# A change to a kernel

A Trainium2 kernel in raw Bass. Each change is traced through the code before it is run; then its result is given, and at the end why.

## The inputs

From the reference program:

~~~python
kernel_name = 'mk_vit_tower_d1_tok_img1024_r4_26cbeb'
~~~

The reference program's inputs, by name, type and shape:

~~~text
x: float32 [32, 3, 112, 112]
L0_tok_W: float32 [256, 768]
L0_tok_b: float32 [256]
L0_attn_w_attn: float32 [256, 768]
L0_attn_w_proj: float32 [256, 256]
L0_attn_lambda_q1: float32 [8]
L0_attn_lambda_q2: float32 [8]
L0_attn_lambda_k1: float32 [8]
L0_attn_lambda_k2: float32 [8]
L0_attn_gamma: float32 [16]
L0_ffn_Wg: float32 [16, 256]
L0_ffn_We_gate: float32 [16, 128, 256]
L0_ffn_We_up: float32 [16, 128, 256]
L0_ffn_We_down: float32 [16, 256, 128]
L0_ffn_Ws_gate: float32 [512, 256]
L0_ffn_Ws_up: float32 [512, 256]
L0_ffn_Ws_down: float32 [256, 512]
L0_ffn_Wsg: float32 [1, 256]
~~~

## The kernel

This version passes the check below. Parts that the changes do not touch are left out, as marked.

~~~python
from contextlib import ExitStack
import concourse.bass as bass
from concourse import mybir
F32 = mybir.dt.float32
F32R = mybir.dt.float32r
BF16 = mybir.dt.bfloat16
I32 = mybir.dt.int32
U32 = mybir.dt.uint32
ALU = mybir.AluOpType
ACT = mybir.ActivationFunctionType
AX = mybir.AxisListType
IMAGES, S, D, PIX = 32, 49, 256, 768
TOK = IMAGES * S
TT = 2 * S
NT = TOK // TT
WTP = 3
KP = PIX // 128
KD = D // 128
HP = 8
VW = 34
VN = 64
SLOT = 64
PARTS = 6
QPART = (0, 0, 1, 1, 0, 2)
KPART = (0, 1, 0, 1, 2, 0)
CHUNK = 4 * S
NCHUNK = TOK // CHUNK
E, TOPK, HID, SH_HID = 16, 2, 128, 512
BLK = 128
BX = 8
NBLK = (TOK * TOPK + E * (BLK - 1)) // BLK
ROW = D + 1
PADROW = 1 << 20
SH = 8 * S
NSH = TOK // SH
SB = SH_HID // 128
EGU = E * KD * 2 * HID
WE = EGU + E * D
SGU = SB * KD * 2 * HID
WSH = SGU + SB * D
STG = 1024
YG = 2
EPS = 1e-5
LAMBDA_INIT = 0.8 - 0.6
BIG = -1e30
C_ID = 0
C_UP = C_ID + 128
C_ONE = C_UP + 128
C_SEL = C_ONE + 128
C_MASK = C_SEL + 128
C_RESET = C_MASK + S
C_IOTA = C_RESET + E * NT
C_BLK = C_IOTA + E
C_TOK = C_BLK + NBLK
C_END = C_TOK + TOPK * NT
# ... lines 56 to 70 left out
def build(nc, xt, wt, tb, wa, wp, gam, lam, wg, we, wsh, cst, out):
    ctx = ExitStack()
    with ctx:
        V, A, T, G, SP = nc.vector, nc.scalar, nc.tensor, nc.gpsimd, nc.sync
        def sem(name):
            return ctx.enter_context(nc.semaphore(name))
        def bc(ap, shape):
            return ap.broadcast_to(shape)
        slots_x = nc.dram_tensor("slots_x", (NBLK * BLK, ROW), F32, kind="Internal").ap()
        picked = nc.dram_tensor("picked", (TOPK * TOK, D), F32, kind="Internal").ap()
        floor = (nc.sbuf_base + 31) // 32 * 32
        ceiling = nc.sbuf_usable_end // 32 * 32
        class Zone:
            def __init__(self, start, end):
                self.at, self.end = start, end
            def take(self, name, shape, dt=F32):
                size = 2 if dt == BF16 else 4
                for n in shape[1:]:
                    size *= n
                t = nc.alloc_sbuf_tensor_at(name, shape, dt, offset=self.at)
                self.at += (size + 31) // 32 * 32
                assert self.at <= self.end, (name, self.at - self.end)
                return t
# ... lines 94 to 107 left out
        woff = keep("woff", [1, NBLK // BX + 1, 2 * BX], I32)
        one_bf = keep("one_bf", [128, 128], BF16)
        up_bf = keep("up_bf", [128, 128], BF16)
        shared = Zone(kept.at, ceiling)
# ... lines 112 to 165 left out
        PT = [ea(f"PT{n}", [TT, 4, 128]) for n in range(2)]
        rz = ea("rz", [128, 2, 8])
        on = ea("on", [128, 2, 8, 16])
# ... lines 169 to 190 left out
        h2T = ea("h2T", [128, KD, TT])
        late = Zone(shared.at, ceiling)
        la = late.take
        we_h = la("we_h", [128, EGU], F32R)
        we_raw = Zone(late.at, ceiling).take("we_raw", [128, EGU])
        we_l = la("we_l", [128, EGU], F32R)
        we_d = la("we_d", [128, E * D])
        sgl = la("sgl", [128, SH])
        hs = la("hs", [128, SH])
        hs_h = [la(f"hs_h{n}", [128, SB, SH], F32R) for n in range(2)]
# ... lines 201 to 216 left out
        eid = ma("eid", [1, NBLK // BX, BX])
# ... lines 218 to 221 left out
        ez1 = ma("ez1", [TT, NT])
        bx = [la(f"bx{n}", [BLK, ROW]) for n in range(BX)]
        ba = Zone(kept.at, shared.at).take
        bxT_h = [ba(f"bxT_h{n}", [128, KD, BLK], F32R) for n in range(4)]
        bxT_l = [ba(f"bxT_l{n}", [128, KD, BLK], F32R) for n in range(4)]
        bsg = [ba(f"bsg{n}", [BLK, HID]) for n in range(2)]
        bh = [ba(f"bh{n}", [BLK, HID]) for n in range(2)]
        bhT = [ba(f"bhT{n}", [HID, BLK]) for n in range(2)]
        by = [ba(f"by{n}", [BLK, D]) for n in range(4)]
        yt = [ba(f"yt{n}", [TT, TOPK, YG, D]) for n in range(NT // YG)]
        bank = [ctx.enter_context(nc.psum_tensor(f"bank{n}", [128, 512], F32)) for n in range(4)]
        pair = ctx.enter_context(nc.psum_tensor("pair", [128, 2, 512], F32))
        bank += [pair[:, n, :] for n in range(2)]
        bank += [ctx.enter_context(nc.psum_tensor(f"bank{n}", [128, 512], F32)) for n in (6, 7)]
# ... lines 236 to 243 left out
        padded, ids_made = sem("padded"), sem("ids_made")
# ... lines 245 to 256 left out
        scored, maxed, centred, turned, exped, weighed = (
            sem(n) for n in ("scored", "maxed", "centred", "turned", "exped", "weighed"))
# ... lines 259 to 271 left out
        gate_diff, slots_known, eids_known, weights_known, routing = (
            sem(n) for n in ("gate_diff", "slots_known", "eids_known", "weights_known", "routing"))
        chosen = sem("chosen")
        counted, e_exp = sem("counted"), sem("e_exp")
        scattered, ids_moved = sem("scattered"), sem("ids_moved")
        wsh_in, we_in = sem("wsh_in"), [sem(f"we_in{n}") for n in range(WE // STG)]
        wsh_hi, wsh_lo, w_hi, w_lo = (sem(n) for n in ("wsh_hi", "wsh_lo", "w_hi", "w_lo"))
        sh_g, sh_u, sh_silu, sh_h, sh_hi, sh_lo, sh_y, sh_acc = (
            sem(n) for n in ("sh_g", "sh_u", "sh_silu", "sh_h", "sh_hi", "sh_lo", "sh_y", "sh_acc"))
        bx_in = [sem(f"bx_in{n}") for n in range(BX)]
        b_turned, b_hi, b_lo, b_gu, b_silu, b_h, b_hturned, b_hT, b_y, b_ykept = (
            sem("b_" + n) for n in ("turned", "hi", "lo", "gu", "silu", "h", "hturned", "hT", "y", "ykept"))
        by_out = [sem(f"by_out{n}") for n in range(4)]
        y_in = [sem(f"y_in{n}") for n in range(NT // YG)]
        part_sum, fin_done, fin_out = sem("part_sum"), sem("fin_done"), sem("fin_out")
        def need(eng, s, value):
            if isinstance(value, int) and value <= 0:
                return
            eng.wait_ge(s, value)
        NW, NG, NS = WE // STG, EGU // STG, WSH // STG
        DOWN_LAG = 5
        NU = NSH * SB
        assert NU == NT and NG * 2 == NU
        def pipeline(eng, steps, count, mod, lead, lag, peel, begin=None):
            def turn(b, q):
                if begin and q == 0:
                    begin(b)
                for ahead, step in steps:
                    if isinstance(b, int) and not 0 <= b + ahead < count:
                        continue
                    step(b + ahead, (q + ahead) % mod)
            for b in range(-lead, peel):
                turn(b, b % mod)
            with eng.Fori(peel // mod, count // mod - 1) as t:
                for q in range(mod):
                    turn(mod * t + q, q)
            for b in range(count - mod, count + lag):
                turn(b, b % mod)
        def embedding(eng, steps):
            pipeline(eng, steps, NT, 2, 1, 3, 4)
        def blocks(eng, steps, begin=None):
            pipeline(eng, steps, NBLK, BX, 2, 2, BX, begin)
        def shared_expert(eng, gate_up, down, split=None):
            for u in range(NU + DOWN_LAG):
                if u < NU:
                    gate_up(u // SB, u % SB, u)
                    if split and u % 2 == 0:
                        split(u // 2)
                if u >= DOWN_LAG:
                    down(u - DOWN_LAG)
        POSTS = (("N", -3),), (("A", -2),), (("P", -2),), (("n", -2), ("G", -3), ("R", -1)), \
            (("N", -2),), (("A", -1),), (("P", -1),), (("n", -1), ("G", -2), ("R", 0))
        LAST_POSTS = (("N", -3),), (("A", -2),), (("P", -2),), (("R", -1), ("n", -2), ("G", -3)), \
            (("N", -2), ("A", -1)), (("P", -1),), (("n", -1), ("G", -2)), (("N", -1), ("G", -1))
        def attention(eng, *steps):
            def half(c, k, cc, last):
                for kind, *lag, step in steps:
                    if kind == "half":
# ... lines 330 to 342 left out
            def chunk(c, cc):
                for k in range(8):
                    half(c, k, cc, isinstance(c, int) and c >= NCHUNK - 1)
# ... lines 346 to 354 left out
        def _(sp):
            def row(value):
                return value if isinstance(value, int) else sp.snap(value)
            def load_x(i, b):
                r = row(i * 128)
                need(sp, x_lo, i - 1)
                need(sp, x_hi, i - 1)
                sp.dma_start(xr[b][:].rearrange("p k t -> p (k t)"), xt[bass.ds(r, 128), :]).then_inc(x_in[b], 16)
# ... lines 363 to 379 left out
            def load_vx(n, c):
                tile = row(2 * c + n // 2)
                free = row(8 * c - 6 + 2 * n)
                sp.wait_ge(v_kept, NT)
                need(sp, weighed, free)
                r = 49 * (n % 2)
                for j in range(2):
                    sp.dma_start(vx[n][49 * j:49 * j + 49, j, 0:HP * VW],
                                 vst[r:r + 49, bass.ds(tile, 1), :, :].rearrange("p a b c -> p (a b c)")).then_inc(vx_in[n], 16)
# ... lines 389 to 402 left out
            for n in range(4):
                load_vx(n, 0)
            def chunk(c, cc, last=False):
                if not last:
                    stack(c + 1, 1 - cc)
                for p in range(2):
                    if not last:
                        load_vx(2 * p, c + 1)
                        load_vx(2 * p + 1, c + 1)
# ... lines 412 to 419 left out
            sp.wait_ge(h2T_lo, NT)
            sp.wait_ge(padded, 16 * NT // 2)
            for n in range(NW):
                to = we_raw[:, n * STG:(n + 1) * STG] if n < NG else we_d[:, (n - NG) * STG:(n - NG + 1) * STG]
                sp.dma_start(to, we[:, n * STG:(n + 1) * STG]).then_inc(we_in[n], 16)
            def load_block(b):
                if b >= BX:
                    sp.wait_ge(by_out[b % 4], 16 * ((b - BX) // 4 + 1))
                sp.dma_start(bx[b % BX][:], slots_x[b * BLK:(b + 1) * BLK, :]).then_inc(bx_in[b % BX], 16)
            sp.wait_ge(eids_known, 3)
            sp.wait_ge(weights_known, 2)
            sp.wait_ge(scattered, 16 * TOPK * NT)
            for b in range(NBLK):
                load_block(b)
            for q in range(4):
                sp.wait_ge(by_out[q], 16 * NBLK // 4)
            for g in range(NT // YG):
                for k in range(TOPK):
                    row0 = k * TOK + g * YG * TT
                    sp.dma_start(yt[g][:, k], picked[row0:row0 + YG * TT, :].rearrange("(t p) d -> p t d", t=YG)).then_inc(y_in[g], 16)
            for g in range(NT // YG):
                sp.wait_ge(fin_done, YG * (g + 1))
                sp.dma_start(out[g * YG * TT:(g + 1) * YG * TT, :].rearrange("(t p) d -> p t d", t=YG),
                             h[:, g * YG:(g + 1) * YG, :]).then_inc(fin_out, 16)
            sp.wait_ge(fin_out, 16 * NT // YG)
        @block.gpsimd
        def _(pool):
            def split_lo(i, b):
                pool.wait_ge(x_hi, i + 1)
                need(pool, embedded, i - 1)
                G.tensor_tensor(x_l[b][:], xr[b][:], x_h[b][:].bitcast(F32), ALU.subtract).then_inc(x_lo, 1)
            split_lo(0, 0)
            split_lo(1, 1)
# ... lines 453 to 455 left out
            G.memset(pad[:, 0:D], 0.0).then_inc(pool_init, 1)
            G.memset(pad[:].bitcast(U32)[:, D:ROW], PADROW).then_inc(pool_init, 1)
            G.memset(three[:], 3.0).then_inc(pool_init, 1)
            G.memset(woff[:], 0).then_inc(pool_init, 1)
# ... lines 460 to 481 left out
            def norm_pair(t):
                G.dma_start(padx[bass.ds(t, 1)].rearrange("a p r d -> (a p) r d"), pad[:].unsqueeze(1).broadcast_to([128, 5, ROW])).then_inc(padded, 16)
                norm_tile(2 * t, 0)
                norm_tile(2 * t + 1, 1)
            for n in range(NS):
                pool.wait_ge(wsh_hi, n + 1)
                cols = slice(n * STG, (n + 1) * STG)
                G.tensor_tensor(wsh_l[:, cols], wsh_raw[:, cols], wsh_h[:, cols].bitcast(F32), ALU.subtract).then_inc(wsh_lo, 1)
            norm_pair(0)
            with pool.Fori(1, NT // 2) as t:
                norm_pair(t)
            pool.wait_ge(slots_known, 1)
            pool.wait_ge(padded, 16 * NT // 2)
            pool.wait_ge(ids_made, 2)
            for k in range(TOPK):
                if k == 1:
                    pool.wait_ge(scattered, 16 * NT)
                    G.tensor_copy(hn2x[:].bitcast(U32)[:, :, D], ids[:, 1, :]).then_inc(ids_moved, 1)
                    pool.wait_ge(ids_moved, 1)
                for i in range(NT):
                    G.indirect_dma_start(out=slots_x, out_offset=bass.IndirectOffsetOnAxis(ap=slot_u[:, k, i:i + 1], axis=0),
                                         in_=hn2x[:, i, :], in_offset=None).then_inc(scattered, 16)
            for b in range(NBLK):
                pool.wait_ge(b_ykept, b + 1)
                pool.wait_ge(bx_in[b % BX], 16 * (b // BX + 1))
                G.indirect_dma_start(out=picked, out_offset=bass.IndirectOffsetOnAxis(ap=bx[b % BX][:].bitcast(U32)[:, D:ROW], axis=0),
                                     in_=by[b % 4][:], in_offset=None, bounds_check=TOPK * TOK - 1, oob_is_err=False).then_inc(by_out[b % 4], 16)
        @block.scalar
        def _(act):
            A.preload_act_table_set("natural_log_exp_and_others")
            for n in range(WTP):
                k = slice(n * KP // WTP, (n + 1) * KP // WTP)
                if n == 0:
                    act.wait_ge(x_in[0], 16)
                    A.activation(x_h[0][:], xr[0][:], ACT.Copy).then_inc(x_hi, 1)
                act.wait_ge(wt_in[n], 16)
                A.activation(wt_h[:, k], wraw[:].rearrange("p (k n) -> p k n", k=KP)[:, k], ACT.Copy).then_inc(wt_hi, 1)
            def split_x(i, b):
                if isinstance(i, int) and i == 0:
                    return
                act.wait_ge(x_in[b], 8 * i + 16 - 8 * b)
                need(act, embedded, i - 1)
                A.activation(x_h[b][:], xr[b][:], ACT.Copy).then_inc(x_hi, 1)
            def split_wa(i, b):
                if isinstance(i, int) and i == 2:
                    act.wait_ge(wa_in, 16)
                    A.activation(wa_h[:], war[:], ACT.Copy).then_inc(wa_hi, 1)
            def guess(i, b):
                act.wait_ge(h_var, i + 1)
                A.activation(ln1[b][:], ve1[b][:], ACT.Ln).then_inc(h_ln, 1)
                act.wait_ge(h_ln, i + 1)
                need(act, h_newton, 3 * i - 3)
                A.activation(y1[b][:], ln1[b][:], ACT.Exp, scale=-0.5).then_inc(h_guess, 1)
            def keep_hT(i, b):
                act.wait_ge(hn_turned, i + 1)
                A.activation(hT_h[:, :, bass.ds(i * TT, TT)],
                             bank[4 + b][:, 0:KD * TT].rearrange("p (k t) -> p k t", k=KD), ACT.Copy).then_inc(hT_hi, 1)
            def part_0(c, m, cc):
                act.wait_ge(qk_made, 4 * c + m + 1)
                need(act, stacked[1 - cc], 192 * (c + cc))
                A.activation(parts[:, m, 0, :], bank[6 + m % 2][:, 0:CHUNK], ACT.Copy,
                             scale=0.125 if m < 2 else 1.0).then_inc(part0, 1)
            def part_1(c, m, cc):
                act.wait_ge(rest1, 4 * c + m + 1)
                A.activation(parts[:, m, 1, :], rest[m % 2][:], ACT.Copy).then_inc(part1, 1)
            def first_qk(m):
                def step(i, b):
                    if isinstance(i, int) and i == NT - 1:
                        for n in (m, m + 1):
                            part_0(0, n, 0)
                            part_1(0, n, 0)
                return step
# ... lines 554 to 566 left out
            def exp_half(c, k, cc):
                u, b = 8 * c + k, k % 2
                act.wait_ge(turned, u + 1)
                need(act, weighed, u - 1)
                A.activation(PT[b][:].rearrange("p a t -> p (a t)"), bank[2 + b][0:TT, :], ACT.Exp).then_inc(exped, 1)
            def post(what, tile, b, c, k):
# ... lines 573 to 589 left out
                elif what == "N":
                    act.wait_ge(hn2_turned, tile + 1)
                    need(act, h2T_lo, tile)
                    need(act, gated, tile)
                    A.activation(h2T[:].rearrange("p k t -> p (k t)"), bank[6 + b][:, 0:KD * TT], ACT.Copy).then_inc(h2T_done, 1)
                    A.activation(hn2x[:, bass.ds(tile, 1), 0:D].rearrange("p a n -> p (a n)"), hn2w[b][:], ACT.Copy).then_inc(hn2_kept, 1)
                    act.wait_ge(h2T_done, tile + 1)
                    A.activation(hn2T_h[:, :, bass.ds(tile * TT, TT)], h2T[:], ACT.Copy).then_inc(h2T_hi, 1)
                elif what == "G":
                    act.wait_ge(gated, tile + 1)
                    A.activation(logits[:, bass.ds(tile, 1), :].rearrange("p a n -> p (a n)"),
                                 bank[7 - b][0:TT, 0:E + 1], ACT.Copy).then_inc(logit_done, 1)
            attention(act, ("qk", 0, part_0), ("half", 1, exp_half), ("qk", 0, part_1), ("post", post))
            act.wait_ge(gate_diff, 1)
            A.activation(ed[:], dl[:], ACT.Exp).then_inc(e_exp, 1)
            A.activation(ez[:], logits[:, :, E], ACT.Exp, scale=-1.0).then_inc(e_exp, 1)
            def split_expert(n):
                act.wait_ge(we_in[n], 16)
                A.activation(we_h[:, n * STG:(n + 1) * STG], we_raw[:, n * STG:(n + 1) * STG], ACT.Copy).then_inc(w_hi, 1)
            def shared_gate_up(c, b, u):
                act.wait_ge(sh_g, u + 1)
                need(act, sh_h, u)
                A.activation(sgl[:], bank[(2 * b) % 4][:, 0:SH], ACT.Silu).then_inc(sh_silu, 1)
                act.wait_ge(sh_h, u + 1)
                need(act, sh_y, 4 * (c - 1))
                A.activation(hs_h[c % 2][:, b, :], hs[:], ACT.Copy).then_inc(sh_hi, 1)
            shared_expert(act, shared_gate_up, lambda t: None, split_expert)
            def block_hi(b, q):
                act.wait_ge(b_turned, b + 1)
                need(act, b_gu, b - 3)
                A.activation(bxT_h[q % 4][:].rearrange("p k t -> p (k t)"), bank[q % 2][:, 0:D], ACT.Copy).then_inc(b_hi, 1)
            def block_silu(b, q):
                par = q % 2
                act.wait_ge(b_gu, b + 1)
                need(act, b_h, b - 1)
                A.activation(bsg[par][:], bank[2 + par][:, 0:HID], ACT.Silu).then_inc(b_silu, 1)
            def block_hT(b, q):
                par = q % 2
                act.wait_ge(b_hturned, b + 1)
                need(act, b_y, b - 1)
                A.activation(bhT[par][:], bank[4 + par][:, 0:BLK], ACT.Copy).then_inc(b_hT, 1)
            blocks(act, [(2, block_hi), (0, block_silu), (-1, block_hT)])
        @block.vector
        def _(dve):
            for n in range(WTP):
                k = slice(n * KP // WTP, (n + 1) * KP // WTP)
                dve.wait_ge(wt_hi, n + 1)
                V.tensor_tensor(wt_l[:, k], wraw[:].rearrange("p (k n) -> p k n", k=KP)[:, k],
                                wt_h[:, k].bitcast(F32), ALU.subtract).then_inc(wt_lo, 1)
            dve.wait_ge(small_in, 64)
            def h_of(i):
                return h[:, bass.ds(i, 1), :].rearrange("p a n -> p (a n)")
            def embed_out(i, b):
                dve.wait_ge(embedded, i + 1)
                V.tensor_tensor(h_of(i), bank[6 + b][0:TT, 0:D], bias[:], ALU.add).then_inc(h_done, 1)
            def stats(i, b):
                dve.wait_ge(small_in, 64)
                dve.wait_ge(h_done, i + 1)
                V.bn_stats(st1[b][:], h_of(i)).then_inc(h_stats, 1)
            def aggregate(i, b):
                dve.wait_ge(small_in, 64)
                dve.wait_ge(h_stats, i + 1)
                V.bn_aggr(mv1[b][:], st1[b][:]).then_inc(h_aggr, 1)
            def variance(i, b):
                dve.wait_ge(h_aggr, i + 1)
                V.tensor_scalar(ve1[b][:], mv1[b][:, 1:2], EPS, None, ALU.add).then_inc(h_var, 1)
            def newton_a(i, b):
                dve.wait_ge(h_guess, i + 1)
                V.scalar_tensor_tensor(yx1[b][:], y1[b][:], ve1[b][:], y1[b][:], ALU.mult, ALU.mult).then_inc(h_newton, 1)
            def newton_b(i, b):
                dve.wait_ge(h_newton, 3 * i + 1)
                V.tensor_scalar(yn1[b][:], yx1[b][:], -0.5, 1.5, ALU.mult, ALU.add).then_inc(h_newton, 1)
            def newton_c(i, b):
                dve.wait_ge(h_newton, 3 * i + 2)
                V.tensor_tensor(rs1[b][:], y1[b][:], yn1[b][:], ALU.mult).then_inc(h_newton, 1)
            def norm(i, b):
                dve.wait_ge(h_newton, 3 * i + 3)
                need(dve, hn_turned, i - 1)
                V.tensor_scalar(hn[b][:], h_of(i), mv1[b][:, 0:1], rs1[b][:], ALU.subtract, ALU.mult).then_inc(hn_done, 1)
            def keep_lo(i, b):
                dve.wait_ge(hT_hi, i + 1)
                V.tensor_tensor(hT_l[:, :, bass.ds(i * TT, TT)],
                                bank[4 + b][:, 0:KD * TT].rearrange("p (k t) -> p k t", k=KD),
                                hT_h[:, :, bass.ds(i * TT, TT)].bitcast(F32), ALU.subtract).then_inc(hT_lo, 1)
            def split_wa(i, b):
                if isinstance(i, int) and i == 2:
                    dve.wait_ge(wa_hi, 1)
                    V.tensor_tensor(wa_l[:], war[:], wa_h[:].bitcast(F32), ALU.subtract).then_inc(wa_lo, 1)
            def qk_rest(c, m, cc):
                dve.wait_ge(part0, 4 * c + m + 1)
                V.scalar_tensor_tensor(rest[m % 2][:], bank[6 + m % 2][:, 0:CHUNK], 0.125 if m < 2 else 1.0, parts[:, m, 0, :],
                                       ALU.mult, ALU.subtract).then_inc(rest1, 1)
            def part_2(c, m, cc):
                dve.wait_ge(part1, 4 * c + m + 1)
                V.tensor_tensor(parts[:, m, 2, :], rest[m % 2][:], parts[:, m, 1, :], ALU.subtract).then_inc(part2, 1)
            def first_qk(m):
                def step(i, b):
                    if isinstance(i, int) and i == NT - 1:
                        for n in (m, m + 1):
                            qk_rest(0, n, 0)
                            part_2(0, n, 0)
                return step
# ... lines 692 to 713 left out
            def halves(c, k):
                return 8 * c + k, k % 2, bank[k % 2][:, 0:8 * S].rearrange("p (m s) -> p m s", m=8)
            def row_max(c, k, cc):
                u, b, s3 = halves(c, k)
                dve.wait_ge(scored, u + 1)
                V.tensor_reduce(smax[b][:], s3, AX.X, ALU.max).then_inc(maxed, 1)
            def centre(c, k, cc):
                u, b, s3 = halves(c, k)
                dve.wait_ge(maxed, u + 1)
                need(dve, turned, u - 1)
                V.tensor_tensor(Sm[b][:].rearrange("p m (j s) -> p (m j) s", j=2), s3,
                                bc(smax[b][:].unsqueeze(2), [128, 8, S]), ALU.subtract).then_inc(centred, 1)
            both_halves = pair[:].rearrange("p b (m n) -> p b m n", n=VN)
            def row_sums(c, k, cc):
                if k % 2:
                    dve.wait_ge(weighed, 8 * c + k + 1)
                    V.reciprocal(rz[:], both_halves[:, :, :, 32]).then_inc(rz_done, 1)
            def normalise(c, k, cc):
                if k % 2:
                    dve.wait_ge(rz_done, 4 * c + k // 2 + 1)
                    for jj in range(2):
                        r = slice(SLOT * jj, SLOT * jj + SLOT)
                        V.tensor_tensor(on[r], both_halves[r, :, :, 16 * jj:16 * jj + 16],
                                        bc(rz[r].unsqueeze(3), [SLOT, 2, 8, 16]), ALU.mult).then_inc(on_done, 1)
            def difference(c, k, cc):
                if k % 2:
                    tile, tb_, img = 2 * c + k // 4, k // 4, k // 2 % 2
                    dve.wait_ge(on_done, 8 * c + 2 * (k // 2) + 2)
                    o4 = on[:].rearrange("p b (m j) d -> p (b m) j d", j=2)
                    need(dve, ao_done, tile - 1)
                    V.scalar_tensor_tensor(att[tb_][:, img], o4[:, :, 1, :], neglam[:, 0:1], o4[:, :, 0, :],
                                           ALU.mult, ALU.add).then_inc(att_done, 1)
# ... lines 746 to 782 left out
            def top2(i):
                dve.wait_ge(logit_done, i + 1)
                V.max(mx8[:, i, :], logits[:, i, 0:E]).then_inc(topped, 1)
                dve.wait_ge(topped, 2 * i + 1)
                V.max_index(ix8[:, i, :], mx8[:, i, :], logits[:, i, 0:E]).then_inc(topped, 1)
            def early_top2(c, k, cc):
                if isinstance(c, int) and c == NCHUNK - 2:
                    top2(k)
                elif isinstance(c, int) and c == NCHUNK - 1 and k >= 4:
                    top2(4 + k)
# ... lines 793 to 798 left out
            def link(ins):
                done[0] += 1
                ins.then_inc(routing, 1)
                dve.wait_ge(routing, done[0])
# ... lines 803 to 832 left out
            link(V.tensor_scalar(eid[:].rearrange("p a b -> p (a b)"), esum[:], float(E - 1), None, ALU.min))
            nq = NBLK // BX
            V.tensor_scalar(woff[:, 0:nq, 0:BX], eid[:], float(KD * 2 * HID), None, ALU.mult).then_inc(eids_known, 1)
            V.tensor_scalar(woff[:, 1:nq + 1, BX:BX + 2], eid[:, :, BX - 2:BX], float(D), None, ALU.mult).then_inc(eids_known, 1)
            V.tensor_scalar(woff[:, 0:nq, BX + 2:2 * BX], eid[:, :, 0:BX - 2], float(D), None, ALU.mult).then_inc(eids_known, 1)
            def split_expert(n):
                dve.wait_ge(w_hi, n + 1)
                V.tensor_tensor(we_l[:, n * STG:(n + 1) * STG], we_raw[:, n * STG:(n + 1) * STG], we_h[:, n * STG:(n + 1) * STG].bitcast(F32),
                                ALU.subtract).then_inc(w_lo, 1)
            dve.wait_ge(weights_known, 2)
            def shared_gate_up(c, b, u):
                dve.wait_ge(sh_silu, u + 1)
                dve.wait_ge(sh_u, u + 1)
                need(dve, sh_hi, u)
                need(dve, sh_lo, u)
                V.tensor_tensor(hs[:], sgl[:], bank[(2 * b + 1) % 4][:, 0:SH], ALU.mult).then_inc(sh_h, 1)
                dve.wait_ge(sh_hi, u + 1)
                need(dve, sh_y, 4 * (c - 1))
                V.tensor_tensor(hs_l[c % 2][:, b, :], hs[:], hs_h[c % 2][:, b, :].bitcast(F32), ALU.subtract).then_inc(sh_lo, 1)
            def shared_down(t):
                dve.wait_ge(sh_y, t + 1)
                V.scalar_tensor_tensor(h_of(t), bank[4 + t % 2][0:TT, 0:D], sig[:, t:t + 1], h_of(t),
                                       ALU.mult, ALU.add).then_inc(sh_acc, 1)
            shared_expert(dve, shared_gate_up, shared_down, split_expert)
            def block_lo(b, q):
                dve.wait_ge(b_hi, b + 1)
                V.tensor_tensor(bxT_l[q % 4][:].rearrange("p k t -> p (k t)"), bank[q % 2][:, 0:D],
                                bxT_h[q % 4][:].rearrange("p k t -> p (k t)").bitcast(F32), ALU.subtract).then_inc(b_lo, 1)
            def block_h(b, q):
                par = q % 2
                dve.wait_ge(b_silu, b + 1)
                need(dve, b_hturned, b - 1)
                V.tensor_tensor(bh[par][:], bsg[par][:], bank[2 + par][:, HID:2 * HID], ALU.mult).then_inc(b_h, 1)
            def block_keep(b, q):
                dve.wait_ge(b_y, b + 1)
                need(dve, by_out[q % 4], 4 * b - 4 * (q % 4))
                V.tensor_copy(by[q % 4][:], bank[6 + q % 2][:, 0:D]).then_inc(b_ykept, 1)
            blocks(dve, [(2, block_lo), (0, block_h), (-2, block_keep)])
            dve.wait_ge(sh_acc, NT)
            for t in range(NT):
                g, q = t // YG, t % YG
                dve.wait_ge(y_in[g], 32)
                V.scalar_tensor_tensor(h_of(t), yt[g][:, 0, q, :], w1[:, t:t + 1], h_of(t), ALU.mult, ALU.add).then_inc(part_sum, 1)
                dve.wait_ge(part_sum, t + 1)
                V.scalar_tensor_tensor(h_of(t), yt[g][:, 1, q, :], w2[:, t:t + 1], h_of(t), ALU.mult, ALU.add).then_inc(fin_done, 1)
        @block.tensor
        def _(pe):
            def product(out, pairs):
                n = 3 * len(pairs)
                for m, (lh, ll, rh, rl) in enumerate(pairs):
                    for q, (a, b) in enumerate(((lh, rh), (lh, rl), (ll, rh))):
                        last = T.matmul(out, a, b, start=(3 * m + q == 0), stop=(3 * m + q == n - 1))
                return last
            def embed(i, b):
                pe.wait_ge(x_lo, i + 1)
                need(pe, h_done, i - 1)
                for k in range(KP):
                    if isinstance(i, int) and i == 0 and k % (KP // WTP) == 0:
                        pe.wait_ge(wt_lo, k // (KP // WTP) + 1)
                    xh, xl, wh, wl = x_h[b][:, k, :], x_l[b][:, k, :], wt_h[:, k, :], wt_l[:, k, :]
                    for q, (lhs, rhs) in enumerate(((xh, wh), (xh, wl), (xl, wh))):
                        last = T.matmul(bank[6 + b][0:TT, 0:D], lhs, rhs, start=(k == 0 and q == 0), stop=(k == KP - 1 and q == 2))
                last.then_inc(embedded, 1)
            def turn_hn(i, b):
                pe.wait_ge(cst_in, 16)
                pe.wait_ge(hn_done, i + 1)
                need(pe, hT_lo, i - 1)
                for k in range(KD):
                    last = T.transpose(bank[4 + b][:, k * TT:(k + 1) * TT], hn[b][:, k * 128:(k + 1) * 128], ident[0:TT, 0:TT])
                last.then_inc(hn_turned, 1)
            def qk(c, m, cc):
                need(pe, rest1, 4 * c + m - 1)
                need(pe, (h2_done, h2T_done, aT_lo, h2_done)[m], 2 * c + (-4, -4, -3, -3)[m])
                tok = bass.ds(c * CHUNK, CHUNK)
                w = slice(m * 128, (m + 1) * 128)
                product(bank[6 + m % 2][:, 0:CHUNK], [(wa_h[:, k, w], wa_l[:, k, w], hT_h[:, k, tok], hT_l[:, k, tok])
                                                      for k in range(KD)]).then_inc(qk_made, 1)
            def first_qk(m):
                def step(i, b):
                    if isinstance(i, int) and i == NT - 1:
                        pe.wait_ge(wa_lo, 1)
                        pe.wait_ge(h_done, NT)
                        for n in (m, m + 1):
                            qk(0, n, 0)
                return step
# ... lines 918 to 941 left out
            def turn(c, k, cc):
                u, b = 8 * c + k, k % 2
                pe.wait_ge(centred, u + 1)
                need(pe, exped, u - 1)
                for m in range(4):
                    last = T.transpose(bank[2 + b][0:TT, m * 128:(m + 1) * 128], Sm[b][:, m, :], ident)
                last.then_inc(turned, 1)
# ... lines 949 to 991 left out
            T.matmul(bank[6][0:TT, 0:E * NT], up_bf[0:TT, 0:TT], rhs, start=True, stop=True)
            T.matmul(bank[7][0:TT, 0:E * NT], one_bf[0:TT, 0:TT], rhs, start=True, stop=True).then_inc(counted, 1)
            pe.wait_ge(wsh_lo, NS)
            def shared_gate_up(c, b, u):
                tok = slice(c * SH, (c + 1) * SH)
                for half_, (s_, free) in enumerate(((sh_g, sh_silu), (sh_u, sh_h))):
                    need(pe, free, u - 1)
                    cols = [slice((b * KD + k) * 2 * HID + half_ * HID, (b * KD + k) * 2 * HID + (half_ + 1) * HID) for k in range(KD)]
                    product(bank[(2 * b + half_) % 4][:, 0:SH], [(wsh_h[:, cols[k]], wsh_l[:, cols[k]], hn2T_h[:, k, tok], hn2T_l[:, k, tok])
                                                                 for k in range(KD)]).then_inc(s_, 1)
            def shared_down(t):
                c, tt = divmod(t, SB)
                rows = slice(tt * TT, (tt + 1) * TT)
                pe.wait_ge(sh_lo, SB * c + SB)
                need(pe, sh_acc, t - 1)
                product(bank[4 + t % 2][0:TT, 0:D], [(hs_h[c % 2][:, b, rows], hs_l[c % 2][:, b, rows],
                                                      wsh_h[:, SGU + b * D:SGU + (b + 1) * D], wsh_l[:, SGU + b * D:SGU + (b + 1) * D])
                                                     for b in range(SB)]).then_inc(sh_y, 1)
            shared_expert(pe, shared_gate_up, shared_down)
            pe.wait_ge(w_lo, NG)
            for n in range(NG, NW):
                pe.wait_ge(we_in[n], 16)
            pe.wait_ge(slots_known, 1)
            pe.wait_ge(eids_known, 3)
            pe.wait_ge(sh_silu, NU)
            pe.wait_ge(sh_h, NU)
            def block_turn(b, q):
                par = q % 2
                pe.wait_ge(bx_in[q], 2 * b + 16 - 2 * q)
                need(pe, b_lo, b - 1)
                for k in range(KD):
                    last = T.transpose(bank[par][:, k * BLK:(k + 1) * BLK], bx[q][:, k * 128:(k + 1) * 128], ident)
                last.then_inc(b_turned, 1)
            offsets = [T.alloc_register(f"offset{n}") for n in range(2 * BX)]
            at = [None] * (2 * BX)
            def expert_weights(b):
                T.load(offsets, woff[:].rearrange("p a n -> p (a n)")[0:1, bass.ds(2 * b, 2 * BX)])
                for n in range(2 * BX):
                    low, high = (0, (E - 1) * KD * 2 * HID) if n < BX else (0, (E - 1) * D)
                    at[n] = T.snap(offsets[n], min_val=low, max_val=high)
            def block_gu(b, q):
                par = q % 2
                e = at[q]
                pe.wait_ge(b_lo, b + 1)
                need(pe, b_h, b - 1)
                product(bank[2 + par][:, 0:2 * HID], [(bxT_h[q % 4][:, k, :], bxT_l[q % 4][:, k, :],
                                                       we_h[:, bass.ds(e + k * 2 * HID, 2 * HID)],
                                                       we_l[:, bass.ds(e + k * 2 * HID, 2 * HID)])
                                                      for k in range(KD)]).then_inc(b_gu, 1)
            def block_hturn(b, q):
                par = q % 2
                pe.wait_ge(b_h, b + 1)
                need(pe, b_hT, b - 1)
                if isinstance(b, int) and b < 2:
                    pe.wait_ge(sh_acc, NT - 1 + b)
                T.transpose(bank[4 + par][:, 0:BLK], bh[par][:], ident).then_inc(b_hturned, 1)
            def block_down(b, q):
                par = q % 2
                e = at[BX + (q + 2) % BX]
                pe.wait_ge(b_hT, b + 1)
                need(pe, b_ykept, b - 1)
                T.matmul(bank[6 + par][:, 0:D], bhT[par][:], we_d[:, bass.ds(e, D)], start=True, stop=True).then_inc(b_y, 1)
            blocks(pe, [(2, block_turn), (0, block_gu), (-1, block_hturn), (-2, block_down)], begin=expert_weights)
def kernel(**inputs):
    import numpy as np
    import concourse.bacc as bacc
    from concourse import mybir as mb
    from concourse.bass_utils import run_bass_kernel_spmd
    a = {k: np.asarray(v) for k, v in inputs.items()}
    P_, G_ = 16, 7
    x = a["x"].reshape(IMAGES, 3, G_, P_, G_, P_).transpose(1, 3, 5, 0, 2, 4).reshape(KP, 128, NT, TT)
    wq, wk, wv = (a["L0_attn_w_attn"][:, n * D:(n + 1) * D] for n in range(3))
    turned = [w.reshape(D, HP, 2, 2, 8).transpose(0, 2, 4, 1, 3).reshape(D, D) for w in (wq, wk)]
    wa = np.concatenate(turned + [wv], axis=1)
    gu = np.concatenate([a["L0_ffn_We_gate"], a["L0_ffn_We_up"]], axis=1)
    sgu = np.concatenate([a["L0_ffn_Ws_gate"].reshape(SB, HID, D), a["L0_ffn_Ws_up"].reshape(SB, HID, D)], axis=1)
    def gate_up(w):
        return w.reshape(w.shape[0], 2 * HID, KD, 128).transpose(3, 0, 2, 1).reshape(128, -1)
    arrays = {
        "xt": x.transpose(2, 1, 0, 3).reshape(NT * 128, KP * TT),
        "wt": a["L0_tok_W"].T.reshape(KP, 128, D).transpose(1, 0, 2).reshape(128, KP * D),
        "tb": a["L0_tok_b"].reshape(1, D),
        "wa": wa.reshape(KD, 128, 3 * D).transpose(1, 0, 2),
        "wp": a["L0_attn_w_proj"].reshape(HP, 2, 16, D).transpose(0, 2, 1, 3).reshape(128, 2, D),
        "gam": np.tile(a["L0_attn_gamma"], HP).reshape(128, 1),
        "lam": np.stack([a["L0_attn_lambda_" + n] for n in ("q1", "q2", "k1", "k2")]).reshape(1, 4, 8),
        "wg": np.concatenate([a["L0_ffn_Wg"], a["L0_ffn_Wsg"]]).T.reshape(KD, 128, E + 1).transpose(1, 0, 2),
        "we": np.concatenate([gate_up(gu), a["L0_ffn_We_down"].transpose(2, 0, 1).reshape(HID, -1)], axis=1),
        "wsh": np.concatenate([gate_up(sgu), a["L0_ffn_Ws_down"].reshape(D, SB, HID).transpose(2, 1, 0).reshape(HID, -1)], axis=1),
        "cst": constants(),
    }
    arrays = {k: np.ascontiguousarray(v) for k, v in arrays.items()}
    nc = bacc.Bacc("TRN2", target_bir_lowering=False, num_devices=1)
    aps = [nc.dram_tensor(k, v.shape, mb.dt.from_np(v.dtype), kind="ExternalInput").ap() for k, v in arrays.items()]
    aps.append(nc.dram_tensor("out", (TOK, D), F32, kind="ExternalOutput").ap())
    build(nc, *aps)
    r = run_bass_kernel_spmd(nc, [arrays], core_ids=[0])
    return np.asarray(r.results[0]["out"]).reshape(IMAGES, S, D)
~~~

## The check

Each version is built for the chip and then run in the instruction-level simulator with its race detector on. The run must end, and the outputs must be finite and agree with the reference within bounds. A version can fail by a data race, a semaphore race, a deadlock, NaN or inf, wrong values, a read of memory that it has not written, or a refusal by the build. The simulator fills memory that was never written with NaN and refuses most reads of bytes that still belong to an earlier tile.

## Change 1, to the kernel above

~~~diff
--- before.py
+++ after.py
@@ -191,10 +191,7 @@
         h2T = ea("h2T", [128, KD, TT])
         late = Zone(shared.at, ceiling)
         la = late.take
-        we_h = la("we_h", [128, EGU], F32R)
-        we_raw = Zone(late.at, ceiling).take("we_raw", [128, EGU])
-        we_l = la("we_l", [128, EGU], F32R)
-        we_d = la("we_d", [128, E * D])
+        we_sb = la("we_sb", [128, WE])
         sgl = la("sgl", [128, SH])
         hs = la("hs", [128, SH])
         hs_h = [la(f"hs_h{n}", [128, SB, SH], F32R) for n in range(2)]
@@ -222,13 +219,14 @@
         ez1 = ma("ez1", [TT, NT])
         bx = [la(f"bx{n}", [BLK, ROW]) for n in range(BX)]
         ba = Zone(kept.at, shared.at).take
-        bxT_h = [ba(f"bxT_h{n}", [128, KD, BLK], F32R) for n in range(4)]
-        bxT_l = [ba(f"bxT_l{n}", [128, KD, BLK], F32R) for n in range(4)]
+        bxT = [ba(f"bxT{n}", [128, KD, BLK]) for n in range(4)]
         bsg = [ba(f"bsg{n}", [BLK, HID]) for n in range(2)]
         bh = [ba(f"bh{n}", [BLK, HID]) for n in range(2)]
         bhT = [ba(f"bhT{n}", [HID, BLK]) for n in range(2)]
-        by = [ba(f"by{n}", [BLK, D]) for n in range(4)]
-        yt = [ba(f"yt{n}", [TT, TOPK, YG, D]) for n in range(NT // YG)]
+        by = [ba(f"by{n}", [BLK, D]) for n in range(BX)]
+        bid = [ba(f"bid{n}", [BLK, 1], U32) for n in range(BX)]
+        ya = Zone(shared.at, ceiling).take
+        yt = [ya(f"yt{n}", [TT, TOPK, YG, D]) for n in range(NT // YG)]
         bank = [ctx.enter_context(nc.psum_tensor(f"bank{n}", [128, 512], F32)) for n in range(4)]
         pair = ctx.enter_context(nc.psum_tensor("pair", [128, 2, 512], F32))
         bank += [pair[:, n, :] for n in range(2)]
@@ -274,24 +272,25 @@
         chosen = sem("chosen")
         counted, e_exp = sem("counted"), sem("e_exp")
         scattered, ids_moved = sem("scattered"), sem("ids_moved")
-        wsh_in, we_in = sem("wsh_in"), [sem(f"we_in{n}") for n in range(WE // STG)]
-        wsh_hi, wsh_lo, w_hi, w_lo = (sem(n) for n in ("wsh_hi", "wsh_lo", "w_hi", "w_lo"))
+        wsh_in, we_in = sem("wsh_in"), sem("we_in")
+        wsh_hi, wsh_lo = sem("wsh_hi"), sem("wsh_lo")
         sh_g, sh_u, sh_silu, sh_h, sh_hi, sh_lo, sh_y, sh_acc = (
             sem(n) for n in ("sh_g", "sh_u", "sh_silu", "sh_h", "sh_hi", "sh_lo", "sh_y", "sh_acc"))
         bx_in = [sem(f"bx_in{n}") for n in range(BX)]
-        b_turned, b_hi, b_lo, b_gu, b_silu, b_h, b_hturned, b_hT, b_y, b_ykept = (
-            sem("b_" + n) for n in ("turned", "hi", "lo", "gu", "silu", "h", "hturned", "hT", "y", "ykept"))
-        by_out = [sem(f"by_out{n}") for n in range(4)]
+        b_turned, b_xT, b_gu, b_silu, b_h, b_hturned, b_hT, b_y, b_ykept = (
+            sem("b_" + n) for n in ("turned", "xT", "gu", "silu", "h", "hturned", "hT", "y", "ykept"))
+        by_out = [sem(f"by_out{n}") for n in range(BX)]
+        id_kept = sem("id_kept")
         y_in = [sem(f"y_in{n}") for n in range(NT // YG)]
         part_sum, fin_done, fin_out = sem("part_sum"), sem("fin_done"), sem("fin_out")
         def need(eng, s, value):
             if isinstance(value, int) and value <= 0:
                 return
             eng.wait_ge(s, value)
-        NW, NG, NS = WE // STG, EGU // STG, WSH // STG
+        NW, NS = WE // STG, WSH // STG
         DOWN_LAG = 5
         NU = NSH * SB
-        assert NU == NT and NG * 2 == NU
+        assert NU == NT
         def pipeline(eng, steps, count, mod, lead, lag, peel, begin=None):
             def turn(b, q):
                 if begin and q == 0:
@@ -311,12 +310,10 @@
             pipeline(eng, steps, NT, 2, 1, 3, 4)
         def blocks(eng, steps, begin=None):
             pipeline(eng, steps, NBLK, BX, 2, 2, BX, begin)
-        def shared_expert(eng, gate_up, down, split=None):
+        def shared_expert(eng, gate_up, down):
             for u in range(NU + DOWN_LAG):
                 if u < NU:
                     gate_up(u // SB, u % SB, u)
-                    if split and u % 2 == 0:
-                        split(u // 2)
                 if u >= DOWN_LAG:
                     down(u - DOWN_LAG)
         POSTS = (("N", -3),), (("A", -2),), (("P", -2),), (("n", -2), ("G", -3), ("R", -1)), \
@@ -420,19 +417,19 @@
             sp.wait_ge(h2T_lo, NT)
             sp.wait_ge(padded, 16 * NT // 2)
             for n in range(NW):
-                to = we_raw[:, n * STG:(n + 1) * STG] if n < NG else we_d[:, (n - NG) * STG:(n - NG + 1) * STG]
-                sp.dma_start(to, we[:, n * STG:(n + 1) * STG]).then_inc(we_in[n], 16)
+                sp.dma_start(we_sb[:, n * STG:(n + 1) * STG], we[:, n * STG:(n + 1) * STG]).then_inc(we_in, 16)
             def load_block(b):
                 if b >= BX:
-                    sp.wait_ge(by_out[b % 4], 16 * ((b - BX) // 4 + 1))
+                    sp.wait_ge(b_turned, b - BX + 1)
+                    sp.wait_ge(id_kept, b - BX + 1)
                 sp.dma_start(bx[b % BX][:], slots_x[b * BLK:(b + 1) * BLK, :]).then_inc(bx_in[b % BX], 16)
             sp.wait_ge(eids_known, 3)
             sp.wait_ge(weights_known, 2)
             sp.wait_ge(scattered, 16 * TOPK * NT)
             for b in range(NBLK):
                 load_block(b)
-            for q in range(4):
-                sp.wait_ge(by_out[q], 16 * NBLK // 4)
+            for q in range(BX):
+                sp.wait_ge(by_out[q], 16 * NBLK // BX)
             for g in range(NT // YG):
                 for k in range(TOPK):
                     row0 = k * TOK + g * YG * TT
@@ -501,11 +498,23 @@
                 for i in range(NT):
                     G.indirect_dma_start(out=slots_x, out_offset=bass.IndirectOffsetOnAxis(ap=slot_u[:, k, i:i + 1], axis=0),
                                          in_=hn2x[:, i, :], in_offset=None).then_inc(scattered, 16)
+            pool.wait_ge(sh_u, NU)
+            def keep_id(b):
+                q = b % BX
+                pool.wait_ge(bx_in[q], 16 * (b // BX + 1))
+                need(pool, by_out[q], 16 * (b // BX))
+                G.tensor_copy(bid[q][:], bx[q][:].bitcast(U32)[:, D:ROW]).then_inc(id_kept, 1)
+            ID_LEAD = 4
+            for b in range(ID_LEAD):
+                keep_id(b)
             for b in range(NBLK):
+                if b + ID_LEAD < NBLK:
+                    keep_id(b + ID_LEAD)
+                q = b % BX
                 pool.wait_ge(b_ykept, b + 1)
-                pool.wait_ge(bx_in[b % BX], 16 * (b // BX + 1))
-                G.indirect_dma_start(out=picked, out_offset=bass.IndirectOffsetOnAxis(ap=bx[b % BX][:].bitcast(U32)[:, D:ROW], axis=0),
-                                     in_=by[b % 4][:], in_offset=None, bounds_check=TOPK * TOK - 1, oob_is_err=False).then_inc(by_out[b % 4], 16)
+                pool.wait_ge(id_kept, b + 1)
+                G.indirect_dma_start(out=picked, out_offset=bass.IndirectOffsetOnAxis(ap=bid[q][:], axis=0),
+                                     in_=by[q][:], in_offset=None, bounds_check=TOPK * TOK - 1, oob_is_err=False).then_inc(by_out[q], 16)
         @block.scalar
         def _(act):
             A.preload_act_table_set("natural_log_exp_and_others")
@@ -603,9 +612,6 @@
             act.wait_ge(gate_diff, 1)
             A.activation(ed[:], dl[:], ACT.Exp).then_inc(e_exp, 1)
             A.activation(ez[:], logits[:, :, E], ACT.Exp, scale=-1.0).then_inc(e_exp, 1)
-            def split_expert(n):
-                act.wait_ge(we_in[n], 16)
-                A.activation(we_h[:, n * STG:(n + 1) * STG], we_raw[:, n * STG:(n + 1) * STG], ACT.Copy).then_inc(w_hi, 1)
             def shared_gate_up(c, b, u):
                 act.wait_ge(sh_g, u + 1)
                 need(act, sh_h, u)
@@ -613,11 +619,11 @@
                 act.wait_ge(sh_h, u + 1)
                 need(act, sh_y, 4 * (c - 1))
                 A.activation(hs_h[c % 2][:, b, :], hs[:], ACT.Copy).then_inc(sh_hi, 1)
-            shared_expert(act, shared_gate_up, lambda t: None, split_expert)
-            def block_hi(b, q):
+            shared_expert(act, shared_gate_up, lambda t: None)
+            def block_xT(b, q):
                 act.wait_ge(b_turned, b + 1)
                 need(act, b_gu, b - 3)
-                A.activation(bxT_h[q % 4][:].rearrange("p k t -> p (k t)"), bank[q % 2][:, 0:D], ACT.Copy).then_inc(b_hi, 1)
+                A.activation(bxT[q % 4][:].rearrange("p k t -> p (k t)"), bank[q % 2][:, 0:D], ACT.Copy).then_inc(b_xT, 1)
             def block_silu(b, q):
                 par = q % 2
                 act.wait_ge(b_gu, b + 1)
@@ -628,7 +634,7 @@
                 act.wait_ge(b_hturned, b + 1)
                 need(act, b_y, b - 1)
                 A.activation(bhT[par][:], bank[4 + par][:, 0:BLK], ACT.Copy).then_inc(b_hT, 1)
-            blocks(act, [(2, block_hi), (0, block_silu), (-1, block_hT)])
+            blocks(act, [(2, block_xT), (0, block_silu), (-1, block_hT)])
         @block.vector
         def _(dve):
             for n in range(WTP):
@@ -833,13 +839,10 @@
             link(V.tensor_scalar(eid[:].rearrange("p a b -> p (a b)"), esum[:], float(E - 1), None, ALU.min))
             nq = NBLK // BX
             V.tensor_scalar(woff[:, 0:nq, 0:BX], eid[:], float(KD * 2 * HID), None, ALU.mult).then_inc(eids_known, 1)
-            V.tensor_scalar(woff[:, 1:nq + 1, BX:BX + 2], eid[:, :, BX - 2:BX], float(D), None, ALU.mult).then_inc(eids_known, 1)
-            V.tensor_scalar(woff[:, 0:nq, BX + 2:2 * BX], eid[:, :, 0:BX - 2], float(D), None, ALU.mult).then_inc(eids_known, 1)
-            def split_expert(n):
-                dve.wait_ge(w_hi, n + 1)
-                V.tensor_tensor(we_l[:, n * STG:(n + 1) * STG], we_raw[:, n * STG:(n + 1) * STG], we_h[:, n * STG:(n + 1) * STG].bitcast(F32),
-                                ALU.subtract).then_inc(w_lo, 1)
+            V.tensor_scalar(woff[:, 1:nq + 1, BX:BX + 2], eid[:, :, BX - 2:BX], float(D), float(EGU), ALU.mult, ALU.add).then_inc(eids_known, 1)
+            V.tensor_scalar(woff[:, 0:nq, BX + 2:2 * BX], eid[:, :, 0:BX - 2], float(D), float(EGU), ALU.mult, ALU.add).then_inc(eids_known, 1)
             dve.wait_ge(weights_known, 2)
+            dve.wait_ge(padded, 16 * NT // 2)
             def shared_gate_up(c, b, u):
                 dve.wait_ge(sh_silu, u + 1)
                 dve.wait_ge(sh_u, u + 1)
@@ -853,11 +856,7 @@
                 dve.wait_ge(sh_y, t + 1)
                 V.scalar_tensor_tensor(h_of(t), bank[4 + t % 2][0:TT, 0:D], sig[:, t:t + 1], h_of(t),
                                        ALU.mult, ALU.add).then_inc(sh_acc, 1)
-            shared_expert(dve, shared_gate_up, shared_down, split_expert)
-            def block_lo(b, q):
-                dve.wait_ge(b_hi, b + 1)
-                V.tensor_tensor(bxT_l[q % 4][:].rearrange("p k t -> p (k t)"), bank[q % 2][:, 0:D],
-                                bxT_h[q % 4][:].rearrange("p k t -> p (k t)").bitcast(F32), ALU.subtract).then_inc(b_lo, 1)
+            shared_expert(dve, shared_gate_up, shared_down)
             def block_h(b, q):
                 par = q % 2
                 dve.wait_ge(b_silu, b + 1)
@@ -865,9 +864,9 @@
                 V.tensor_tensor(bh[par][:], bsg[par][:], bank[2 + par][:, HID:2 * HID], ALU.mult).then_inc(b_h, 1)
             def block_keep(b, q):
                 dve.wait_ge(b_y, b + 1)
-                need(dve, by_out[q % 4], 4 * b - 4 * (q % 4))
-                V.tensor_copy(by[q % 4][:], bank[6 + q % 2][:, 0:D]).then_inc(b_ykept, 1)
-            blocks(dve, [(2, block_lo), (0, block_h), (-2, block_keep)])
+                need(dve, by_out[q], 2 * b - 2 * q)
+                V.tensor_copy(by[q][:], bank[6 + q % 2][:, 0:D]).then_inc(b_ykept, 1)
+            blocks(dve, [(0, block_h), (-2, block_keep)])
             dve.wait_ge(sh_acc, NT)
             for t in range(NT):
                 g, q = t // YG, t % YG
@@ -1008,9 +1007,7 @@
                                                       wsh_h[:, SGU + b * D:SGU + (b + 1) * D], wsh_l[:, SGU + b * D:SGU + (b + 1) * D])
                                                      for b in range(SB)]).then_inc(sh_y, 1)
             shared_expert(pe, shared_gate_up, shared_down)
-            pe.wait_ge(w_lo, NG)
-            for n in range(NG, NW):
-                pe.wait_ge(we_in[n], 16)
+            pe.wait_ge(we_in, 16 * NW)
             pe.wait_ge(slots_known, 1)
             pe.wait_ge(eids_known, 3)
             pe.wait_ge(sh_silu, NU)
@@ -1018,7 +1015,7 @@
             def block_turn(b, q):
                 par = q % 2
                 pe.wait_ge(bx_in[q], 2 * b + 16 - 2 * q)
-                need(pe, b_lo, b - 1)
+                need(pe, b_xT, b - 1)
                 for k in range(KD):
                     last = T.transpose(bank[par][:, k * BLK:(k + 1) * BLK], bx[q][:, k * 128:(k + 1) * 128], ident)
                 last.then_inc(b_turned, 1)
@@ -1027,17 +1024,17 @@
             def expert_weights(b):
                 T.load(offsets, woff[:].rearrange("p a n -> p (a n)")[0:1, bass.ds(2 * b, 2 * BX)])
                 for n in range(2 * BX):
-                    low, high = (0, (E - 1) * KD * 2 * HID) if n < BX else (0, (E - 1) * D)
+                    low, high = (0, (E - 1) * KD * 2 * HID) if n < BX else (0, EGU + (E - 1) * D)
                     at[n] = T.snap(offsets[n], min_val=low, max_val=high)
             def block_gu(b, q):
                 par = q % 2
                 e = at[q]
-                pe.wait_ge(b_lo, b + 1)
+                pe.wait_ge(b_xT, b + 1)
                 need(pe, b_h, b - 1)
-                product(bank[2 + par][:, 0:2 * HID], [(bxT_h[q % 4][:, k, :], bxT_l[q % 4][:, k, :],
-                                                       we_h[:, bass.ds(e + k * 2 * HID, 2 * HID)],
-                                                       we_l[:, bass.ds(e + k * 2 * HID, 2 * HID)])
-                                                      for k in range(KD)]).then_inc(b_gu, 1)
+                for k in range(KD):
+                    last = T.matmul(bank[2 + par][:, 0:2 * HID], bxT[q % 4][:, k, :], we_sb[:, bass.ds(e + k * 2 * HID, 2 * HID)],
+                                    start=(k == 0), stop=(k == KD - 1))
+                last.then_inc(b_gu, 1)
             def block_hturn(b, q):
                 par = q % 2
                 pe.wait_ge(b_h, b + 1)
@@ -1050,7 +1047,7 @@
                 e = at[BX + (q + 2) % BX]
                 pe.wait_ge(b_hT, b + 1)
                 need(pe, b_ykept, b - 1)
-                T.matmul(bank[6 + par][:, 0:D], bhT[par][:], we_d[:, bass.ds(e, D)], start=True, stop=True).then_inc(b_y, 1)
+                T.matmul(bank[6 + par][:, 0:D], bhT[par][:], we_sb[:, bass.ds(e, D)], start=True, stop=True).then_inc(b_y, 1)
             blocks(pe, [(2, block_turn), (0, block_gu), (-1, block_hturn), (-2, block_down)], begin=expert_weights)
 def kernel(**inputs):
     import numpy as np
~~~

### Trace

1. The diff in order.
   - `we_h`, `we_raw`, `we_l`, `we_d` become one F32 `we_sb` of WE columns; later `la` tiles move down.
   - `bxT_h/l` become `bxT`; `by` grows to 8; `bid` (8, U32) is new; `yt` moves to `Zone(shared.at, ceiling)`.
   - Semaphores: one `we_in`, `b_xT` for `b_hi`/`b_lo`, 8 `by_out`, new `id_kept`; `w_hi`, `w_lo` go.
   - The assert and `shared_expert` lose the split.
   - SP: weight DMAs to `we_sb`; `load_block` waits on `b_turned` and `id_kept`; final waits over 8 semaphores.
   - Pool: `sh_u` wait, `keep_id`, scatter through `bid`.
   - ACT: split gone, `block_xT`.
   - DVE: `woff` adds EGU, new `padded` wait, `block_lo` gone, `block_keep` on `by_out[q]`.
   - PE: waits `we_in` 16*NW, plain F32 matmuls, new bounds.

2. Sizes. EGU = 16*2*256 = 8192, WE = 12288, so `we_sb` takes 49152 bytes. The old group took 32768 + 32768 + 16384 = 81920, so `sgl` and what follows sit 32768 lower. The `ba` zone held 8192 + 3072 + 4096 + 8*4096 = 48128 bytes; it now holds 4096 + 3072 + 8192 + 256 = 15616, so it fits. `yt` takes 8*4096 = 32768 from `shared.at`, inside `we_sb`. Space shrinks everywhere.

3. Does `yt` overwrite weights still in use? It covers `we_sb` columns 0 to 8191. SP first waits for every `by_out[q]` at 16*40//8 = 80. NBLK = 5168//128 = 40, so each semaphore gets five scatters. Each scatter waits `b_ykept`, which waits `b_y`, and PE matmuls complete in program order. All 40 blocks have read their weights, so the final wait covers the reuse. DVE reads `yt[g]` after `y_in[g]` is 32, two DMAs of 16.

4. `we_in`: twelve DMAs of 16 give 192 = 16*NW, and PE waits only for the full 192. The Trainium skill's DMA page warns about intermediate values of a semaphore shared by DMAs in flight; the full total is unambiguous. No other engine waits on it.

5. Offsets. Down offset: e*256 + 8192, at most 12032, and 12032 + 256 = 12288 = WE. Gate-up: 15*512 + 256 + 256 = 7936 at the largest, inside EGU. Row 0 columns 8 and 9 of `woff` stay 0 from the memset, within the range (0, 12032); they serve blocks -2 and -1, which the pipeline skips. At b = 32, column 8 of row 4 holds block 30. At b = 40 row 5 exists, with columns 8 and 9 for blocks 38 and 39. All integers are small and exact in fp32.

6. `bx` reuse. Does dropping the `by_out` wait expose the id column? Readers of `bx[q]` are the PE transpose and `keep_id`. For b = 8 SP waits `b_turned` 1 and `id_kept` 1; for b = 20, 13 and 13; for b = 39, 32 and 32. Both readers of block b-8 are finished. Both also waited on `bx_in[q]` first, so its next increments follow those waits. The scatter now reads `bid`, not `bx`.

7. `bid` and `by` reuse. `keep_id(b)` waits `by_out[q]` at 16*(b//8): 0 for b = 7, 16 for b = 8, 64 for b = 39. That means the scatter of b-8 has read `bid[q]`. The scatter waits `id_kept` b+1 on Pool itself, which also covers the Q7 cores not being ordered by consecutive Pool instructions. `block_keep` waits 2b-2q: 0 at b = 0 to 7, 16 at b = 8. In the Fori at t = 2, q = 0, block 14 has slot 6 and gives 28-12 = 16, right for its second use. The `tensor_copy` is U32 to U32 in SBUF, with values up to 2^20, exact.

8. Deadlock through `ID_LEAD`? At Pool iteration b, `keep_id(b+4)` needs block b+4 loaded, hence `b_turned` and `id_kept` at b-3, and the scatter of b-4, already issued. At b = 4, block 8 needs block 0 turned, kept and scattered. PE turning block b-4 depends on `b_xT` of earlier blocks, which needs `b_gu` of older ones, and on `b_ykept` for block b-11 and older, whose `by_out` waits reach at most b-19. Everything is behind Pool, so there is no cycle. Pool waits `sh_u` 16 before this; PE's shared expert needs `wsh_lo`, posted by Pool earlier, and neither ACT nor DVE there waits on later Pool work.

9. `bid` is written while the shared down products may still run. It lies at bytes 15360 to 15615 of the shared zone. The order of that zone's tiles is not printed. `sh_u` at 16 means all gate and up matmuls have finished, so `hn2T` tiles and gate-up weight columns are free. If `wsh_h` and `wsh_l` (12288 each) came first, `bid` would fall at column 768 of `wsh_l`, below SGU = 2048, also free. The shown arrangements close; others cannot be settled. `bxT` and `by` are written after `b_turned` and `b_y`, behind PE's down matmuls.

10. Banks with `block_lo` gone. Turn waits `b_xT` b-1: bank b%2 was emptied by block b-2, and ACT is now the only reader. `block_xT` waits `b_gu` b-3, freeing `bxT[q%4]` of b-4. `block_gu` waits `b_xT` b+1 and `b_h` b-1. Banks 0 to 3 from the shared expert are covered by `sh_silu` and `sh_h` at 16; banks 4 and 5 by `sh_acc`. F32 operands on both sides, 256 columns, are legal and more exact than the three-product form.

11. Moved tiles against early ones. Removed with the split are `we_in` on ACT and `w_hi` on DVE, which ordered later shared-expert writes behind SP's `padded` wait. DVE now waits `padded` 128 itself, covering `hs`, `hs_l`, and through `sh_h` ACT's `hs_h`. ACT's first `sgl` write has no such wait, but its address relative to `pad` is not printed. SP's DMA now also lands on bytes 0 to 32767 of the zone, formerly written only by ACT after its attention code. It waits `h2T_lo` 16 and `padded` 128; whether the gating operands lie there depends on left-out allocations. Likewise for the routing tiles taken by `ma`. This stays open without a printed conflict.

12. Weighing. Counts, offsets, reuse and progress all close. The riskiest new accesses are the earlier weight DMA into the low 32 KiB and the shifted late tiles, guarded by `sp.wait_ge(h2T_lo, NT)`, the `padded` waits and `pool.wait_ge(sh_u, NU)`. If a fault exists, a data race over an unseen early tile comes first. The printed lines show none, so a pass is forecast.

Verdict before the run: it passes the check (chance of passing: 75 in 100).

### Result

The version passed the check. It also gave the right result on a Trainium2 chip.

## Why change 1 passed

A near version failed with a data race:

~~~text
RaceCondition: Single-core race (core 0)
WRITE(hs_l1_168) without proper synchronization with prior op READ(pad_90) that updates padded to 128, but this WRITE only waited on padded >= 0. The prior op is SDMA packets on SWDGE queue 0 (qPoolDynamic) engines 0,1,2,3,4,5,6,7,8,9,10,11,12,13,14,15 (#7 on engine 0).
Prior Instruction I-868 :  PL DMACopy out=[dt.float32@slots_x_set:R[Pool_tmp_866][[257, 640], [1, 1], [1, 257]], R64[Pool_bcreg1_lo:Pool_bcreg1_hi]] in=[dt.float32@pad_90_set:[[257, 128], [0, 5], [1, 257]], R64[Pool_bcreg1_lo:Pool_bcreg1_hi]] queue=qPoolDynamic mode=Copy oob_is_err=True cce_op=AluOpType.bypass single_packet=False ant_dge_precooked=False  update:S[padded]+=16
[cut]
~~~

From that version to this one (the hunks that bear on the fault; 8 others are left out):

~~~diff
--- before.py
+++ after.py
@@ -827,4 +843,5 @@
             V.tensor_scalar(woff[:, 0:nq, BX + 2:2 * BX], eid[:, :, 0:BX - 2], float(D), float(EGU), ALU.mult, ALU.add).then_inc(eids_known, 1)
             dve.wait_ge(weights_known, 2)
+            dve.wait_ge(padded, 16 * NT // 2)
             def shared_gate_up(c, b, u):
                 dve.wait_ge(sh_silu, u + 1)
~~~

The easiest place to break was the shared expert's writes into tiles that moved down. `we_sb` takes 49152 bytes where `we_h`, `we_l` (with `we_raw` over it) and `we_d` took 81920, so `hs_l` sits 32768 bytes lower.

The near version's message names the pair: the write of `hs_l1` against the read of `pad` by the Pool DMA in `norm_pair`, which updates `padded` to 128. The write had waited only for `padded >= 0`. The line that differs and answers it is `dve.wait_ge(padded, 16 * NT // 2)`, 16*16//2 = 128, placed before DVE's `shared_gate_up`. It covers `hs` and `hs_l`, and through `sh_h` also ACT's `hs_h`.

In the kernel before the change, `hs_l[1]` is first written at u = 4. By then `split_expert(0)` had waited on `w_hi`, which follows ACT's `we_in[0]`, which follows SP's `padded` wait. That chain went with the split. Whether the old address met `pad` is not printed.

The deciding rule comes from the message: the overwrite must be ordered behind the DMA's read. The Trainium skill's DMA page gives the means, the full completion count. `id_kept`, `b_turned` and the eight `by_out` semaphores likewise order the reuse of `bx`, `bid` and `by`.

The trace in hindsight. Step 11 decided it: it listed the waits that left with the split and found the `padded` wait that replaces them for `hs`, `hs_l` and `hs_h`.

Step 5 is false in one sum: "15*512 + 256 + 256 = 7936 at the largest". The sum is 8192; 7936 is the last start column, and the slice ends exactly at EGU, so the conclusion stands.

Step 9 guessed the order of the tiles in the shared zone. Step 11 left open ACT's `sgl` write, SP's DMA into the low 32768 bytes and the `ma` tiles, all resting on left-out allocations. The pass shows that the checker found no conflict there; the addresses remain unprinted.

To carry over. When a change removes a stage and moves tiles down, list the waits that went with the stage, and check that each engine writing a moved tile still waits, itself or through another engine's semaphore as ACT does through `sh_h`, for the full count of any DMA that reads the bytes beneath it.
